# A change to a kernel

A Trainium2 kernel in Tile. Each change is traced through the code before it is run; then its result is given, and at the end why.

## The inputs

From the reference program:

~~~python
kernel_name = 'mk_xattn_seq_d1_seqx_r2_ee4a18'
_drawn_inputs = setup_inputs
def setup_inputs(seed: int=0):
    np.random.seed(seed)
    _w = jnp.asarray
    def _rec_inputs():
        import jax
        import jax.numpy as jnp
        _rk = jax.random.key(seed)
        x = 7.22e-05 + 1 * jax.random.normal(jax.random.fold_in(_rk, 1), (32, 512, 512), jnp.float32)
        _lenS = 512 - jax.random.randint(jax.random.fold_in(_rk, 7), (32,), 0, max(1, 512 // 4) + 1, jnp.int32)
        _lenS2 = 77 - jax.random.randint(jax.random.fold_in(_rk, 8), (32,), 0, max(1, 77 // 4) + 1, jnp.int32)
        _ctx_1024P = jax.random.normal(jax.random.fold_in(_rk, 11), (32, 16, 512), jnp.float32)
        _ctx_1024c = jax.random.dirichlet(jax.random.fold_in(_rk, 511), 0.3 * jnp.ones((16,), jnp.float32), (32, 77))
        _ctx_1024t = jnp.einsum('bsk,bkd->bsd', _ctx_1024c, _ctx_1024P)
        _ctx_1024t = _ctx_1024t * jax.lax.rsqrt(jnp.mean(jnp.square(_ctx_1024t)) + 1e-12) * 0.953939
        ctx_1024 = 4.13588e-05 + 0.999923 * (_ctx_1024t + 0.3 * jax.random.normal(jax.random.fold_in(_rk, 611), (32, 77, 512), jnp.float32))
        return (x, ctx_1024)
    x, ctx_1024 = _rec_inputs()
    def _L0_xattn_setup():
        import jax, jax.numpy as jnp
        import numpy as np
        EPS = 1e-06
        ROPE_BASE = 10000.0
        def rmsnorm(x, w):
            return x * jax.lax.rsqrt(jnp.mean(x * x, axis=-1, keepdims=True) + EPS) * w
        def rope(t, offset, head_dim):
            T = t.shape[1]
            half = head_dim // 2
            inv_freq = 1.0 / ROPE_BASE ** (jnp.arange(0, half, dtype=jnp.float32) / half)
            pos = jnp.arange(T, dtype=jnp.float32) + offset
            ang = pos[:, None] * inv_freq[None, :]
            cos = jnp.concatenate([jnp.cos(ang), jnp.cos(ang)], axis=-1)[None, :, None, :]
            sin = jnp.concatenate([jnp.sin(ang), jnp.sin(ang)], axis=-1)[None, :, None, :]
            t1, t2 = (t[..., :half], t[..., half:])
            rot = jnp.concatenate([-t2, t1], axis=-1)
            return t * cos + rot * sin
        key = jax.random.key(seed)
        ks = jax.random.split(key, 6)
        B, Td, Te, d = (4, 1024, 1024, 512)
        s = 1.0 / np.sqrt(d)
        return {'x': jax.random.normal(ks[0], (B, Td, d), jnp.float32), 'encoder_out': jax.random.normal(ks[1], (B, Te, d), jnp.float32), 'norm_w': jnp.ones((d,), jnp.float32), 'Wq': jax.random.normal(ks[2], (d, d), jnp.float32) * s, 'Wkv': jax.random.normal(ks[3], (2 * d, d), jnp.float32) * s, 'Wo': jax.random.normal(ks[4], (d, d), jnp.float32) * s, 'decoder_offset': 0}
    _L0_xattn_all = _L0_xattn_setup()
    _L0_xattn_in = {k: v for k, v in _L0_xattn_all.items() if k in ('norm_w', 'Wq', 'Wkv', 'Wo')}
    del _L0_xattn_all
    return {'x': x, 'ctx_1024': ctx_1024, 'L0_xattn_norm_w': _L0_xattn_in['norm_w'], 'L0_xattn_Wq': _L0_xattn_in['Wq'], 'L0_xattn_Wkv': _L0_xattn_in['Wkv'], 'L0_xattn_Wo': _L0_xattn_in['Wo']}
def setup_inputs(seed=0):
    import zlib
    import numpy as np
    out = dict(_drawn_inputs(seed))
    spreads = {'L0_xattn_norm_w': (1.0, 0.2)}
    factors = {}
    for name, (base, spread) in spreads.items():
        noise = np.random.default_rng([zlib.crc32(name.encode()), seed]).standard_normal(out[name].shape)
        drawn = base * np.exp(spread * noise) if base else spread * noise
        out[name] = jnp.asarray(drawn.astype(out[name].dtype))
    for name, factor in factors.items():
        out[name] = (out[name] * factor).astype(out[name].dtype)
    return out
~~~

## The kernel

This version passes the check below.

~~~python
from contextlib import ExitStack
import concourse.bass as bass
import concourse.tile as tile
from concourse import bass_isa, mybir
from concourse._compat import with_exitstack
from concourse.masks import make_identity
F16 = mybir.dt.float16
F32 = mybir.dt.float32
F32R = mybir.dt.float32r
AF = mybir.ActivationFunctionType
ALU = mybir.AluOpType
AX = mybir.AxisListType
PSUM = bass.MemoryType.PSUM
DRAM = bass.MemoryType.DRAM
B, T, D, NK, H, HD = 32, 512, 512, 77, 16, 32
P = 128
NC = D // P
NT = T // P
KP = 78
GB = 6
GROUPS = [(b0, min(GB, B - b0)) for b0 in range(0, B, GB)]
EPS = 1e-6
P_SCALE = 2.0 ** 15
V_SCALE = 2.0 ** 14
SWAP_HALVES = [(i + HD // 2) % HD for i in range(HD)]
@with_exitstack
def xattn_kernel(ctx: ExitStack, tc: tile.TileContext, xT, ctxT, nw, wqT, wkT, wvT, woT,
                 cosq, sinq, cosk, sink, outT):
    nc = tc.nc
    const = ctx.enter_context(tc.tile_pool(name="const", bufs=1))
    dram = ctx.enter_context(tc.tile_pool(name="dram", bufs=1, space=DRAM))
    xp = ctx.enter_context(tc.tile_pool(name="xp", bufs=1))
    ident = const.tile([P, P], F32, name="ident")
    make_identity(nc, ident)
    ones = const.tile([P, 1], F32, name="ones")
    nc.gpsimd.memset(ones, 1.0)
    mhalf = const.tile([P, NT], F32, name="mhalf")
    nc.gpsimd.memset(mhalf, -0.5)
    nw_sb = const.tile([P, NC], F32, name="nw_sb")
    nc.sync.dma_start(nw_sb, nw)
    cq = const.tile([P, T], F32, name="cq")
    sq_ = const.tile([P, T], F32, name="sq_")
    ck = const.tile([P, NK], F32, name="ck")
    sk = const.tile([P, NK], F32, name="sk")
    vinv = const.tile([P, len(GROUPS)], F32, name="vinv")
    wq_h = const.tile([P, NC, D], F32R, name="wq_h")
    wq_l = const.tile([P, NC, D], F32R, name="wq_l")
    wo_h = const.tile([P, NC, D], F32R, name="wo_h")
    wo_l = const.tile([P, NC, D], F32R, name="wo_l")
    kd = dram.tile([P, B, NC, 2 * KP], F32, name="kd")
    vd = dram.tile([B * NK, 2, D], F16, name="vd")
    def split(dst_h, dst_l, src):
        nc.scalar.copy(dst_h, src)
        nc.vector.tensor_tensor(dst_l, src, dst_h, ALU.subtract)
    with tc.tile_pool(name="kvw", bufs=1) as kvw, \
            tc.tile_pool(name="kvs", bufs=2) as kvs, \
            tc.tile_pool(name="kvp", bufs=4, space=PSUM) as kvp:
        wk_h = kvw.tile([P, NC, D], F32R, name="wk_h")
        wk_l = kvw.tile([P, NC, D], F32R, name="wk_l")
        wv_h = kvw.tile([P, NC, D], F32R, name="wv_h")
        wv_l = kvw.tile([P, NC, D], F32R, name="wv_l")
        def load_weight(w, dst_h, dst_l, scaled=False):
            raw = kvs.tile([P, NC, D], F32, name="raw", tag="raw")
            nc.sync.dma_start(raw, w.rearrange("(c p) d -> p c d", p=P))
            for c in range(NC):
                if scaled:
                    nc.vector.tensor_scalar(raw[:, c, :], raw[:, c, :], nw_sb[:, c : c + 1], None, ALU.mult)
                split(dst_h[:, c, :], dst_l[:, c, :], raw[:, c, :])
        def load_ctx(b0, n):
            nt = n * NK
            w = -(-nt // P) * P
            raw = kvs.tile([P, NC, 4 * P], F32, name="craw", tag="craw")
            c_h = kvs.tile([P, NC, 4 * P], F32R, name="c_h", tag="c_h")
            c_l = kvs.tile([P, NC, 4 * P], F32R, name="c_l", tag="c_l")
            nc.sync.dma_start(raw[:, :, :w], ctxT.rearrange("(c p) t -> p c t", p=P)[:, :, b0 * NK : b0 * NK + w])
            for c in range(NC):
                split(c_h[:, c, :w], c_l[:, c, :w], raw[:, c, :w])
            return c_h, c_l
        load_weight(wvT, wv_h, wv_l)
        first = load_ctx(*GROUPS[0])
        load_weight(wkT, wk_h, wk_l)
        nc.sync.dma_start(ck, cosk)
        nc.sync.dma_start(sk, sink)
        nc.sync.dma_start(cq, cosq)
        nc.sync.dma_start(sq_, sinq)
        for gi, (b0, n) in enumerate(GROUPS):
            nt = n * NK
            c_h, c_l = first if gi == 0 else load_ctx(b0, n)
            ntile = -(-nt // P)
            va = kvs.tile([P, 4, D], F32, name="va", tag="va")
            vmax = kvs.tile([P, 4], F32, name="vmax", tag="vmax")
            nc.gpsimd.memset(vmax, 0.0)
            for t in range(ntile):
                rows = min(P, nt - t * P)
                pv = kvp.tile([P, D], F32, name="pv", tag="acc")
                n_mm = 0
                for lh, rh in ((c_h, wv_h), (c_h, wv_l), (c_l, wv_h)):
                    for c in range(NC):
                        nc.tensor.matmul(pv, lh[:, c, t * P : (t + 1) * P], rh[:, c, :],
                                         start=n_mm == 0, stop=n_mm == 3 * NC - 1)
                        n_mm += 1
                nc.scalar.copy(va[:rows, t, :], pv[:rows])
                nc.vector.tensor_reduce(vmax[:rows, t : t + 1], pv[:rows], AX.X, ALU.max, apply_absolute_value=True)
            gm = kvs.tile([P, 1], F32, name="gm", tag="gm")
            nc.vector.tensor_reduce(gm, vmax, AX.X, ALU.max)
            ga = kvs.tile([P, 1], F32, name="ga", tag="ga")
            nc.gpsimd.partition_all_reduce(ga, gm, P, bass_isa.ReduceOp.max)
            nc.vector.tensor_scalar(ga, ga, 1e-30, None, ALU.max)
            vs = kvs.tile([P, 1], F32, name="vs", tag="vs")
            nc.vector.reciprocal(vs, ga)
            nc.vector.tensor_scalar(vs, vs, V_SCALE, None, ALU.mult)
            nc.vector.tensor_scalar(vinv[:, gi : gi + 1], ga, 1.0 / (V_SCALE * P_SCALE), None, ALU.mult)
            for t in range(ntile):
                rows = min(P, nt - t * P)
                v16 = kvs.tile([P, 2, D], F16, name="v16", tag="v16")
                nc.scalar.activation(v16[:rows, 0, :], va[:rows, t, :], AF.Copy, scale=vs[:rows])
                nc.vector.scalar_tensor_tensor(v16[:rows, 1, :], va[:rows, t, :], vs[:rows], v16[:rows, 0, :],
                                               ALU.mult, ALU.subtract)
                r0 = b0 * NK + t * P
                nc.sync.dma_start(vd[r0 : r0 + rows], v16[:rows])
            for g in range(NC):
                pk = kvp.tile([P, D], F32, name="pk", tag="acc")
                n_mm = 0
                for lh, rh in ((wk_h, c_h), (wk_h, c_l), (wk_l, c_h)):
                    for c in range(NC):
                        nc.tensor.matmul(pk[:, :nt], lh[:, c, g * P : (g + 1) * P], rh[:, c, :nt],
                                         start=n_mm == 0, stop=n_mm == 3 * NC - 1)
                        n_mm += 1
                kc = kvs.tile([P, GB, NK], F32, name="kc", tag="kc")
                ks = kvs.tile([P, GB, NK], F32, name="ks", tag="ks")
                kst = kvs.tile([P, GB, 2, KP], F32R, name="kst", tag="kst")
                pk3 = pk[:, :nt].rearrange("p (b k) -> p b k", k=NK)
                nc.vector.tensor_tensor(kc[:, :n], pk3, ck.unsqueeze(1).to_broadcast([P, n, NK]), ALU.mult)
                nc.vector.stream_shuffle(ks[:, :n], pk3, SWAP_HALVES)
                nc.gpsimd.tensor_tensor(ks[:, :n], ks[:, :n], sk.unsqueeze(1).to_broadcast([P, n, NK]), ALU.mult)
                nc.gpsimd.tensor_tensor(kc[:, :n], kc[:, :n], ks[:, :n], ALU.add)
                nc.gpsimd.memset(kst[:, :n, :, NK:KP].bitcast(F32), 0.0)
                nc.scalar.copy(kst[:, :n, 0, :NK], kc[:, :n])
                nc.vector.tensor_tensor(kst[:, :n, 1, :NK], kc[:, :n], kst[:, :n, 0, :NK], ALU.subtract)
                nc.sync.dma_start(kd[:, b0 : b0 + n, g, :],
                                  kst[:, :n].bitcast(F32).rearrange("p b x k -> p b (x k)"))
        load_weight(wqT, wq_h, wq_l, scaled=True)
        load_weight(woT, wo_h, wo_l)
    pers = ctx.enter_context(tc.tile_pool(name="pers", bufs=1))
    wk = ctx.enter_context(tc.tile_pool(name="wk", bufs=2))
    p_q = ctx.enter_context(tc.tile_pool(name="p_q", bufs=1, space=PSUM))
    p_s = ctx.enter_context(tc.tile_pool(name="p_s", bufs=2, space=PSUM))
    p_av = ctx.enter_context(tc.tile_pool(name="p_av", bufs=1, space=PSUM))
    p_o = ctx.enter_context(tc.tile_pool(name="p_o", bufs=1, space=PSUM))
    kbs, phs, pls = [], [], []
    for i in range(2):
        kb = pers.tile([P, NC, 4, 2 * KP], F32R, name=f"kb{i}")
        nc.gpsimd.memset(kb.bitcast(F32), 0.0)
        kbs.append(kb)
        for lst, nm in ((phs, "ph"), (pls, "pl")):
            t = pers.tile([P, NT, 4, P], F16, name=f"{nm}{i}")
            nc.gpsimd.memset(t, 0.0)
            lst.append(t)
    def batch_prep(b):
        x = xp.tile([P, NC, T], F32, name="x", tag="x", bufs=4)
        nc.sync.dma_start(x, xT[b].rearrange("(c p) t -> p c t", p=P))
        kb = kbs[b % 2]
        for j in range(4):
            nc.sync.dma_start(kb.bitcast(F32)[32 * j : 32 * j + 32, :, j, :], kd[32 * j : 32 * j + 32, b])
        v = wk.tile([NK, 2, D], F16, name="v", tag="v", bufs=2)
        nc.sync.dma_start(v, vd[b * NK : (b + 1) * NK])
        xh = wk.tile([P, NC, T], F32R, name="xh", tag="xh", bufs=1)
        nc.gpsimd.dma_start(xh, x)
        xl = wk.tile([P, NC, T], F32R, name="xl", tag="xl", bufs=1)
        for c in range(NC):
            nc.gpsimd.tensor_tensor(xl[:, c, :], x[:, c, :], xh[:, c, :], ALU.subtract)
        s = wk.tile([P, T], F32, name="s", tag="s", bufs=1)
        sqs = []
        for i in range(2):
            sq = wk.tile([P, 2, T], F32, name=f"sqr{i}", tag=f"sqr{i}", bufs=1)
            nc.scalar.activation(sq, x[:, 2 * i : 2 * i + 2, :], AF.Square)
            sqs.append(sq)
        nc.gpsimd.tensor_tensor(sqs[0], sqs[0], sqs[1], ALU.add)
        nc.gpsimd.tensor_tensor(s, sqs[0][:, 0, :], sqs[0][:, 1, :], ALU.add)
        ss = p_q.tile([P, T], F32, name="ss", tag="q")
        for t in range(NT):
            nc.tensor.matmul(ss[:, t : t + 1], s[:, t * P : (t + 1) * P], ones, start=True, stop=True)
        ms = wk.tile([P, NT], F32, name="ms", tag="ms")
        nc.vector.tensor_scalar(ms, ss[:, :NT], 1.0 / D, EPS, ALU.mult, ALU.add)
        rs = wk.tile([P, NT], F32, name="rs", tag="rs")
        nc.gpsimd.tensor_tensor(rs, ms, mhalf, ALU.pow)
        rb = p_q.tile([P, T], F32, name="rb", tag="q")
        for t in range(NT):
            nc.tensor.matmul(rb[:, t * P : (t + 1) * P], rs[:, t : t + 1].to_broadcast([P, P]), ident,
                             is_transpose=True, start=True, stop=True)
        cs = wk.tile([P, T], F32, name="cs", tag="cs")
        sn = wk.tile([P, T], F32, name="sn", tag="sn")
        nc.vector.tensor_tensor(cs, rb, cq, ALU.mult)
        nc.vector.tensor_tensor(sn, rb, sq_, ALU.mult)
        return x, xh, xl, cs, sn, kb, v
    def step_a(b, g, prep):
        x, xh, xl, cs, sn, kb, v = prep
        pq = p_q.tile([P, T], F32, name="pq", tag="q")
        n_mm = 0
        for lh, rh in ((wq_h, xh), (wq_l, xh), (wq_h, xl)):
            for c in range(NC):
                nc.tensor.matmul(pq, lh[:, c, g * P : (g + 1) * P], rh[:, c, :],
                                 start=n_mm == 0, stop=n_mm == 3 * NC - 1)
                n_mm += 1
        qc = wk.tile([P, T], F32, name="qc", tag="qc")
        qs = wk.tile([P, T], F32, name="qs", tag="qs")
        nc.vector.stream_shuffle(qs, pq, SWAP_HALVES)
        nc.vector.tensor_tensor(qc, pq, cs, ALU.mult)
        nc.gpsimd.tensor_tensor(qs, qs, sn, ALU.mult)
        nc.gpsimd.tensor_tensor(qc, qc, qs, ALU.add)
        qh = wk.tile([P, T], F32R, name="qh", tag="qh")
        ql = wk.tile([P, T], F32R, name="ql", tag="ql")
        nc.scalar.copy(qh, qc)
        nc.gpsimd.tensor_tensor(ql, qc, qh, ALU.subtract)
        i = (b * NC + g) % 2
        e = wk.tile([P, NT, 4, NK], F32, name="e", tag="e")
        nm = wk.tile([P, NT, 4], F32, name="nm", tag="nm")
        sm = wk.tile([P, NT, 4], F32, name="sm", tag="sm")
        for t in range(NT):
            ps = p_s.tile([P, 4, KP], F32, name="ps", tag="s")
            qt = slice(t * P, (t + 1) * P)
            nc.tensor.matmul(ps, qh[:, qt], kb[:, g, :, :KP], start=True, stop=False)
            nc.tensor.matmul(ps, qh[:, qt], kb[:, g, :, KP:], start=False, stop=False)
            nc.tensor.matmul(ps, ql[:, qt], kb[:, g, :, :KP], start=False, stop=True)
            nc.vector.tensor_reduce(nm[:, t, :], ps[:, :, :NK], AX.X, ALU.max, negate=True)
            for j in range(4):
                nc.scalar.activation(e[:, t, j, :], ps[:, j, :NK], AF.Exp, bias=nm[:, t, j : j + 1],
                                     accum_out=sm[:, t, j : j + 1])
        r = wk.tile([P, NT, 4], F32, name="r", tag="r")
        nc.vector.reciprocal(r, sm)
        e3 = e.rearrange("p t j k -> p (t j) k")
        nc.vector.scalar_tensor_tensor(e3, e3, P_SCALE,
                                       r.rearrange("p t j -> p (t j)").unsqueeze(2).to_broadcast([P, NT * 4, NK]),
                                       ALU.mult, ALU.mult)
        ph, pl = phs[i], pls[i]
        ph3 = ph.rearrange("p t j k -> p (t j) k")[:, :, :NK]
        pl3 = pl.rearrange("p t j k -> p (t j) k")[:, :, :NK]
        nc.scalar.copy(ph3, e3)
        nc.vector.tensor_tensor(pl3, e3, ph3, ALU.subtract)
        th = wk.tile([P, NT, 4, P], F16, name="th", tag="th")
        tl = wk.tile([P, NT, 4, P], F16, name="tl", tag="tl")
        for dst, src in ((th, ph), (tl, pl)):
            nc.sync.dma_start_transpose(dst.rearrange("k t j q -> k (t j) q"),
                                        src.rearrange("p t j k -> p (t j k)"))
        return th, tl
    def step_b(b, g, prep, pt, po):
        x, v = prep[0], prep[6]
        th, tl = pt
        av = p_av.tile([P, T], F32, name="av", tag="av")
        for k, (vi, t) in enumerate(((0, th), (1, th), (0, tl))):
            for j in range(4):
                h = 4 * g + j
                nc.tensor.matmul(av[32 * j : 32 * j + 32, :], v[:, vi, h * HD : (h + 1) * HD], t[:NK, :, j, :],
                                 start=k == 0, stop=k == 2)
        inv = vinv[:, b // GB : b // GB + 1]
        ah = wk.tile([P, T], F32R, name="ah", tag="ah")
        al = wk.tile([P, T], F32R, name="al", tag="al")
        nc.scalar.activation(ah, av, AF.Copy, scale=inv)
        nc.vector.scalar_tensor_tensor(al, av, inv, ah, ALU.mult, ALU.subtract)
        for m in range(NC):
            ms = slice(m * P, (m + 1) * P)
            nc.tensor.matmul(po[m], wo_h[:, g, ms], ah, start=g == 0, stop=False)
            nc.tensor.matmul(po[m], wo_l[:, g, ms], ah, start=False, stop=False)
            nc.tensor.matmul(po[m], wo_h[:, g, ms], al, start=False, stop=g == NC - 1)
        if g == NC - 1:
            o = outT[b].rearrange("(m p) t -> p m t", p=P)
            for m in range(NC):
                nc.vector.tensor_tensor(x[:, m, :], x[:, m, :], po[m], ALU.add)
                nc.sync.dma_start(o[:, m, :], x[:, m, :])
    po = None
    for b in range(B):
        prep = batch_prep(b)
        po = [p_o.tile([P, T], F32, name=f"po{m}", tag=f"po{m}") for m in range(NC)]
        for g in range(NC):
            pt = step_a(b, g, prep)
            step_b(b, g, prep, pt, po)
def _rope_tables(n, scale):
    import numpy as np
    half = HD // 2
    inv = (np.float32(1.0) / np.float32(10000.0) ** (np.arange(half, dtype=np.float32) / np.float32(half))).astype(np.float32)
    ang = np.arange(n, dtype=np.float32)[None, :] * inv[:, None]
    c, s = np.cos(ang).astype(np.float32), np.sin(ang).astype(np.float32)
    cos = np.tile(np.concatenate([c, c], 0), (P // HD, 1))
    sin = np.tile(np.concatenate([-s, s], 0), (P // HD, 1))
    return (cos * np.float32(scale)).astype(np.float32), (sin * np.float32(scale)).astype(np.float32)
def kernel(x, ctx_1024, L0_xattn_norm_w, L0_xattn_Wq, L0_xattn_Wkv, L0_xattn_Wo):
    import numpy as np
    import concourse.bacc as bacc
    from concourse.bass_utils import run_bass_kernel_spmd
    x, c, w = np.asarray(x), np.asarray(ctx_1024), np.asarray(L0_xattn_norm_w)
    wq, wkv, wo = np.asarray(L0_xattn_Wq), np.asarray(L0_xattn_Wkv), np.asarray(L0_xattn_Wo)
    ntok = GROUPS[-1][0] * NK + -(-GROUPS[-1][1] * NK // P) * P
    ctxT = np.zeros((D, ntok), np.float32)
    ctxT[:, : B * NK] = c.reshape(B * NK, D).T
    cosq, sinq = _rope_tables(T, 1.0)
    cosk, sink = _rope_tables(NK, 1.0 / np.sqrt(HD))
    arrays = {
        "xT": np.ascontiguousarray(x.transpose(0, 2, 1)),
        "ctxT": ctxT,
        "nw": np.ascontiguousarray(w.reshape(NC, P).T),
        "wqT": np.ascontiguousarray(wq.T),
        "wkT": np.ascontiguousarray(wkv[:D].T),
        "wvT": np.ascontiguousarray(wkv[D:].T),
        "woT": np.ascontiguousarray(wo.T),
        "cosq": cosq, "sinq": sinq, "cosk": cosk, "sink": sink,
    }
    nc = bacc.Bacc("TRN2", target_bir_lowering=False, num_devices=1)
    args = [nc.dram_tensor(f"in_{k}", a.shape, F32, kind="ExternalInput").ap() for k, a in arrays.items()]
    out = nc.dram_tensor("outT", (B, D, T), F32, kind="ExternalOutput").ap()
    with tile.TileContext(nc) as tc:
        xattn_kernel(tc, *args, out)
    r = run_bass_kernel_spmd(nc, [{f"in_{k}": a for k, a in arrays.items()}], core_ids=[0])
    return np.ascontiguousarray(r.results[0]["outT"].transpose(0, 2, 1))
~~~

## The check

Each version is built for the chip and then run in the instruction-level simulator with its race detector on. The run must end, and the outputs must be finite and agree with the reference within bounds. A version can fail by a data race, a semaphore race, a deadlock, NaN or inf, wrong values, a read of memory that it has not written, or a refusal by the build. The simulator fills memory that was never written with NaN and refuses most reads of bytes that still belong to an earlier tile. Tile gives a tile its slot at its first write; tiles of one tag take their slots in the order in which the code first writes them, while other ready work may be reordered; a deadlock over slots is found when the kernel is built.

## Change 1, to the kernel above

~~~diff
--- before.py
+++ after.py
@@ -143,10 +143,10 @@
         load_weight(woT, wo_h, wo_l)
     pers = ctx.enter_context(tc.tile_pool(name="pers", bufs=1))
     wk = ctx.enter_context(tc.tile_pool(name="wk", bufs=2))
-    p_q = ctx.enter_context(tc.tile_pool(name="p_q", bufs=1, space=PSUM))
-    p_s = ctx.enter_context(tc.tile_pool(name="p_s", bufs=2, space=PSUM))
+    p_q = ctx.enter_context(tc.tile_pool(name="p_q", bufs=2, space=PSUM))
+    p_s = ctx.enter_context(tc.tile_pool(name="p_s", bufs=3, space=PSUM))
     p_av = ctx.enter_context(tc.tile_pool(name="p_av", bufs=1, space=PSUM))
-    p_o = ctx.enter_context(tc.tile_pool(name="p_o", bufs=1, space=PSUM))
+    p_o = ctx.enter_context(tc.tile_pool(name="p_o", bufs=2, space=PSUM))
     kbs, phs, pls = [], [], []
     for i in range(2):
         kb = pers.tile([P, NC, 4, 2 * KP], F32R, name=f"kb{i}")
@@ -156,63 +156,66 @@
             t = pers.tile([P, NT, 4, P], F16, name=f"{nm}{i}")
             nc.gpsimd.memset(t, 0.0)
             lst.append(t)
-    def batch_prep(b):
-        x = xp.tile([P, NC, T], F32, name="x", tag="x", bufs=4)
-        nc.sync.dma_start(x, xT[b].rearrange("(c p) t -> p c t", p=P))
+    xs, xhs, xls, rss, vts, qhs, qls, pts, ahs, als = ({} for _ in range(10))
+    def load_x(b):
+        xs[b] = [xp.tile([P, 2, T], F32, name="x", tag="x", bufs=5) for _ in range(2)]
+        for i in range(2):
+            nc.sync.dma_start(xs[b][i], xT[b].rearrange("(c p) t -> p c t", p=P)[:, 2 * i : 2 * i + 2, :])
+    def load_kv(b):
         kb = kbs[b % 2]
         for j in range(4):
             nc.sync.dma_start(kb.bitcast(F32)[32 * j : 32 * j + 32, :, j, :], kd[32 * j : 32 * j + 32, b])
         v = wk.tile([NK, 2, D], F16, name="v", tag="v", bufs=2)
         nc.sync.dma_start(v, vd[b * NK : (b + 1) * NK])
-        xh = wk.tile([P, NC, T], F32R, name="xh", tag="xh", bufs=1)
-        nc.gpsimd.dma_start(xh, x)
-        xl = wk.tile([P, NC, T], F32R, name="xl", tag="xl", bufs=1)
-        for c in range(NC):
-            nc.gpsimd.tensor_tensor(xl[:, c, :], x[:, c, :], xh[:, c, :], ALU.subtract)
-        s = wk.tile([P, T], F32, name="s", tag="s", bufs=1)
+        vts[b] = v
+    def split_x(b, i):
+        xh = wk.tile([P, 2, T], F32R, name="xh", tag="xh", bufs=4)
+        xl = wk.tile([P, 2, T], F32R, name="xl", tag="xl", bufs=4)
+        nc.gpsimd.dma_start(xh, xs[b][i])
+        for c in range(2):
+            nc.gpsimd.tensor_tensor(xl[:, c, :], xs[b][i][:, c, :], xh[:, c, :], ALU.subtract)
+        xhs[b, i], xls[b, i] = xh, xl
+    def rms(b):
         sqs = []
         for i in range(2):
-            sq = wk.tile([P, 2, T], F32, name=f"sqr{i}", tag=f"sqr{i}", bufs=1)
-            nc.scalar.activation(sq, x[:, 2 * i : 2 * i + 2, :], AF.Square)
+            sq = wk.tile([P, 2, T], F32, name="sqr", tag="sqr", bufs=2)
+            nc.scalar.activation(sq, xs[b][i], AF.Square)
+            nc.gpsimd.tensor_tensor(sq[:, 0, :], sq[:, 0, :], sq[:, 1, :], ALU.add)
             sqs.append(sq)
-        nc.gpsimd.tensor_tensor(sqs[0], sqs[0], sqs[1], ALU.add)
-        nc.gpsimd.tensor_tensor(s, sqs[0][:, 0, :], sqs[0][:, 1, :], ALU.add)
-        ss = p_q.tile([P, T], F32, name="ss", tag="q")
+        s = sqs[0][:, 0, :]
+        nc.gpsimd.tensor_tensor(s, s, sqs[1][:, 0, :], ALU.add)
+        ss = p_o.tile([P, T], F32, name="ss", tag="po")
         for t in range(NT):
             nc.tensor.matmul(ss[:, t : t + 1], s[:, t * P : (t + 1) * P], ones, start=True, stop=True)
         ms = wk.tile([P, NT], F32, name="ms", tag="ms")
         nc.vector.tensor_scalar(ms, ss[:, :NT], 1.0 / D, EPS, ALU.mult, ALU.add)
-        rs = wk.tile([P, NT], F32, name="rs", tag="rs")
+        rs = wk.tile([P, NT], F32, name="rs", tag="rs", bufs=3)
         nc.gpsimd.tensor_tensor(rs, ms, mhalf, ALU.pow)
-        rb = p_q.tile([P, T], F32, name="rb", tag="q")
-        for t in range(NT):
-            nc.tensor.matmul(rb[:, t * P : (t + 1) * P], rs[:, t : t + 1].to_broadcast([P, P]), ident,
-                             is_transpose=True, start=True, stop=True)
-        cs = wk.tile([P, T], F32, name="cs", tag="cs")
-        sn = wk.tile([P, T], F32, name="sn", tag="sn")
-        nc.vector.tensor_tensor(cs, rb, cq, ALU.mult)
-        nc.vector.tensor_tensor(sn, rb, sq_, ALU.mult)
-        return x, xh, xl, cs, sn, kb, v
-    def step_a(b, g, prep):
-        x, xh, xl, cs, sn, kb, v = prep
+        rss[b] = rs
+    def q_proj(n):
+        b, g = divmod(n, NC)
         pq = p_q.tile([P, T], F32, name="pq", tag="q")
         n_mm = 0
-        for lh, rh in ((wq_h, xh), (wq_l, xh), (wq_h, xl)):
-            for c in range(NC):
-                nc.tensor.matmul(pq, lh[:, c, g * P : (g + 1) * P], rh[:, c, :],
-                                 start=n_mm == 0, stop=n_mm == 3 * NC - 1)
-                n_mm += 1
+        for i in range(2):
+            for lh, rh in ((wq_h, xhs[b, i]), (wq_l, xhs[b, i]), (wq_h, xls[b, i])):
+                for c in range(2):
+                    nc.tensor.matmul(pq, lh[:, 2 * i + c, g * P : (g + 1) * P], rh[:, c, :],
+                                     start=n_mm == 0, stop=n_mm == 3 * NC - 1)
+                    n_mm += 1
         qc = wk.tile([P, T], F32, name="qc", tag="qc")
         qs = wk.tile([P, T], F32, name="qs", tag="qs")
         nc.vector.stream_shuffle(qs, pq, SWAP_HALVES)
-        nc.vector.tensor_tensor(qc, pq, cs, ALU.mult)
-        nc.gpsimd.tensor_tensor(qs, qs, sn, ALU.mult)
+        nc.vector.tensor_tensor(qc, pq, cq, ALU.mult)
+        nc.gpsimd.tensor_tensor(qs, qs, sq_, ALU.mult)
         nc.gpsimd.tensor_tensor(qc, qc, qs, ALU.add)
         qh = wk.tile([P, T], F32R, name="qh", tag="qh")
         ql = wk.tile([P, T], F32R, name="ql", tag="ql")
         nc.scalar.copy(qh, qc)
         nc.gpsimd.tensor_tensor(ql, qc, qh, ALU.subtract)
-        i = (b * NC + g) % 2
+        qhs[n], qls[n] = qh, ql
+    def scores(n):
+        b, g = divmod(n, NC)
+        qh, ql, kb, rs = qhs.pop(n), qls.pop(n), kbs[b % 2], rss[b]
         e = wk.tile([P, NT, 4, NK], F32, name="e", tag="e")
         nm = wk.tile([P, NT, 4], F32, name="nm", tag="nm")
         sm = wk.tile([P, NT, 4], F32, name="sm", tag="sm")
@@ -223,29 +226,31 @@
             nc.tensor.matmul(ps, qh[:, qt], kb[:, g, :, KP:], start=False, stop=False)
             nc.tensor.matmul(ps, ql[:, qt], kb[:, g, :, :KP], start=False, stop=True)
             nc.vector.tensor_reduce(nm[:, t, :], ps[:, :, :NK], AX.X, ALU.max, negate=True)
+            nc.vector.tensor_scalar(nm[:, t, :], nm[:, t, :], rs[:, t : t + 1], None, ALU.mult)
             for j in range(4):
                 nc.scalar.activation(e[:, t, j, :], ps[:, j, :NK], AF.Exp, bias=nm[:, t, j : j + 1],
-                                     accum_out=sm[:, t, j : j + 1])
+                                     scale=rs[:, t : t + 1], accum_out=sm[:, t, j : j + 1])
         r = wk.tile([P, NT, 4], F32, name="r", tag="r")
         nc.vector.reciprocal(r, sm)
         e3 = e.rearrange("p t j k -> p (t j) k")
         nc.vector.scalar_tensor_tensor(e3, e3, P_SCALE,
                                        r.rearrange("p t j -> p (t j)").unsqueeze(2).to_broadcast([P, NT * 4, NK]),
                                        ALU.mult, ALU.mult)
-        ph, pl = phs[i], pls[i]
+        ph, pl = phs[n % 2], pls[n % 2]
         ph3 = ph.rearrange("p t j k -> p (t j) k")[:, :, :NK]
         pl3 = pl.rearrange("p t j k -> p (t j) k")[:, :, :NK]
-        nc.scalar.copy(ph3, e3)
+        nc.gpsimd.tensor_scalar(ph3, e3, 1.0, 0.0, ALU.mult, ALU.add)
         nc.vector.tensor_tensor(pl3, e3, ph3, ALU.subtract)
         th = wk.tile([P, NT, 4, P], F16, name="th", tag="th")
         tl = wk.tile([P, NT, 4, P], F16, name="tl", tag="tl")
         for dst, src in ((th, ph), (tl, pl)):
             nc.sync.dma_start_transpose(dst.rearrange("k t j q -> k (t j) q"),
                                         src.rearrange("p t j k -> p (t j k)"))
-        return th, tl
-    def step_b(b, g, prep, pt, po):
-        x, v = prep[0], prep[6]
-        th, tl = pt
+        pts[n] = th, tl
+    def values(n):
+        b, g = divmod(n, NC)
+        th, tl = pts.pop(n)
+        v = vts[b]
         av = p_av.tile([P, T], F32, name="av", tag="av")
         for k, (vi, t) in enumerate(((0, th), (1, th), (0, tl))):
             for j in range(4):
@@ -253,27 +258,50 @@
                 nc.tensor.matmul(av[32 * j : 32 * j + 32, :], v[:, vi, h * HD : (h + 1) * HD], t[:NK, :, j, :],
                                  start=k == 0, stop=k == 2)
         inv = vinv[:, b // GB : b // GB + 1]
-        ah = wk.tile([P, T], F32R, name="ah", tag="ah")
-        al = wk.tile([P, T], F32R, name="al", tag="al")
+        ah = wk.tile([P, T], F32R, name="ah", tag="ah", bufs=6)
+        al = wk.tile([P, T], F32R, name="al", tag="al", bufs=6)
         nc.scalar.activation(ah, av, AF.Copy, scale=inv)
         nc.vector.scalar_tensor_tensor(al, av, inv, ah, ALU.mult, ALU.subtract)
-        for m in range(NC):
-            ms = slice(m * P, (m + 1) * P)
-            nc.tensor.matmul(po[m], wo_h[:, g, ms], ah, start=g == 0, stop=False)
-            nc.tensor.matmul(po[m], wo_l[:, g, ms], ah, start=False, stop=False)
-            nc.tensor.matmul(po[m], wo_h[:, g, ms], al, start=False, stop=g == NC - 1)
-        if g == NC - 1:
-            o = outT[b].rearrange("(m p) t -> p m t", p=P)
-            for m in range(NC):
-                nc.vector.tensor_tensor(x[:, m, :], x[:, m, :], po[m], ALU.add)
-                nc.sync.dma_start(o[:, m, :], x[:, m, :])
-    po = None
-    for b in range(B):
-        prep = batch_prep(b)
-        po = [p_o.tile([P, T], F32, name=f"po{m}", tag=f"po{m}") for m in range(NC)]
+        ahs[n], als[n] = ah, al
+    def out_proj(b, m):
+        po = p_o.tile([P, T], F32, name="po", tag="po")
+        ms = slice(m * P, (m + 1) * P)
         for g in range(NC):
-            pt = step_a(b, g, prep)
-            step_b(b, g, prep, pt, po)
+            ah, al = ahs[NC * b + g], als[NC * b + g]
+            nc.tensor.matmul(po, wo_h[:, g, ms], ah, start=g == 0, stop=False)
+            nc.tensor.matmul(po, wo_l[:, g, ms], ah, start=False, stop=False)
+            nc.tensor.matmul(po, wo_h[:, g, ms], al, start=False, stop=g == NC - 1)
+        x = xs[b][m // 2][:, m % 2, :]
+        nc.vector.tensor_tensor(x, x, po, ALU.add)
+        nc.sync.dma_start(outT[b, ms, :], x)
+    N = B * NC
+    LQ, LA, LO = 2, 2, 1
+    load_x(0)
+    load_kv(0)
+    split_x(0, 0)
+    split_x(0, 1)
+    rms(0)
+    for n in range(-LQ, N + LA + LO + NC):
+        b, g = divmod(n, NC)
+        if 0 <= n < N:
+            scores(n)
+        if 0 <= n - LA < N:
+            values(n - LA)
+        if 0 <= n + LQ < N:
+            q_proj(n + LQ)
+        if 0 <= n - LA - LO - NC + 1 < N:
+            out_proj(*divmod(n - LA - LO - NC + 1, NC))
+        b, g = divmod(n + LQ + NC, NC)
+        if 0 < b < B:
+            if g == 0:
+                load_x(b)
+                rms(b)
+            elif g == 1:
+                load_kv(b)
+            elif g == 2:
+                split_x(b, 0)
+            else:
+                split_x(b, 1)
 def _rope_tables(n, scale):
     import numpy as np
     half = HD // 2
~~~

### Trace

1. The diff, hunk by hunk.
 - PSUM pools: `p_q` goes from 1 to 2, `p_s` from 2 to 3, and `p_o` from four tags of one slot to one tag `po` with 2.
 - `batch_prep` is cut into `load_x` (tag `x`, [P,2,T], bufs=5, two tiles a batch), `load_kv`, `split_x` (tags `xh`, `xl`, bufs=4) and `rms` (tag `sqr`; `ss` now in `p_o` tag `po`; `rs` bufs=3). The broadcast `rb`, `cs`, `sn` disappear.
 - `q_proj` rotates with `cq`, `sq_` unnormalised.
 - `scores` multiplies `nm` by `rs` and gives Exp `scale=rs[...]`. `ph3` is now written by GpSimd.
 - `values` stores `ah`, `al` with bufs=6.
 - `out_proj(b, m)` opens its own `po` and updates half `m // 2` of x.
 - The driver is a skewed loop over n from -2 to 134, with LQ=2, LA=2, LO=1.

2. PSUM space. Every tile is one bank: `q` 2, `s` 3 (4*78*4 = 1248 bytes, one bank), `av` 1, `po` 2. That is 8 of 8 banks, so the build has room.

3. SBUF space, bytes per partition.
 - const: four weights 32768; `cq`, `sq_` 4096; `ident` 512; `ck`, `sk` 2*308 padded to 640; small tiles about 160. Total about 38176.
 - xp: 5*4096 = 20480.
 - pers: `kb` 4*4*156*4 = 9984 twice, 19968; `ph`, `pl` 4*4096 = 16384. Total 36352.
 - wk: `v` 4096; `xh`, `xl` 32768; `sqr` 8192; `qc`, `qs`, `qh`, `ql` 16384; `e` 9856; `th`, `tl` 16384; `ah`, `al` 24576; `nm`, `sm`, `r`, `ms`, `rs` about 550. Total about 112806.
 - Sum about 207814, against about 208 KiB = 212992 usable. It fits with about 5 KB left.

4. Is the moved normalisation right? The rotation is linear and rs depends on the token only. The token is the partition of `ps`, and `rs[:, t : t + 1]` is [P,1] for that same token block. Exp gets rs*score + (-max*rs), and rs is positive, so the maximum remains the maximum. The values agree. The mixed read of x by `rms` and `split_x` precedes the x update in `out_proj`.

5. Operands. `nc.gpsimd.tensor_scalar(ph3, e3, ...)` touches SBUF only, on both sides. `rms` uses GpSimd on SBUF only; `ss` in PSUM is read by VectorE. The ScalarE scale is a [P,1] pointer, which the engine takes. Nothing illegal shows here.

6. kb and v. `load_kv(b)` runs at n = 4b-5, after `scores(4b-5)`, the last reader of `kbs[b % 2]` for batch b-2. That is in order. The v slot of b-2 is still read by `values(4b-6)` and `values(4b-5)` at n = 4b-4 and 4b-3. The v load merely has to wait: those values need only `pts` already produced by earlier scores, so no cycle arises from v alone.

7. xh and xl. `split_x(b,0)` at n = 4b-4 reuses the tile of (b-2,0), last read by `q_proj(4b-5)` at n = 4b-7. This is free. rs(b) at n = 4b-6 takes the slot of b-3, last read by scores at n = 4b-9. Also free.

8. ah and al. Tile k+6 takes the slot of tile k. For batch 0, ah(6) is wanted at n=8, while ah(0) is last read by `out_proj(0,3)` at n=9. Does `out_proj(0,3)` need values(6)? It reads `ahs[0..3]` only, so later ready work can pass the waiting activation. Not a cycle through ah alone; the `po` order must be checked too.

9. x slots: how long is each half live? `load_x(b)` is written at n = 4b-6 (batch 0 ahead of the loop). The last accessors are in `out_proj`: `nc.vector.tensor_tensor(x, x, po, ALU.add)` and the output DMA. `out_proj(b, m)` runs at n = 4b+m+6, so half 0 ends with m=1 at n = 4b+7 and half 1 with m=3 at n = 4b+9. Numbering the x tiles in code order: batch 0 is 0,1; batch 1 is 2,3; batch 2 is 4,5. With bufs=5, tiles 0 to 4 get slots at once. Tile 5 (batch 2, half 1) must wait until a slot is given back. Tile 0 is the first that can be, and its last accessor is in `out_proj(0,1)` at n=7. Tiles 1 to 4 are released later still.

10. Can that wait be served? At n=2, `divmod(2+6, 4)` = (2,0), so `load_x(2)` and `rms(2)` are written. `rms(2)` squares both halves, adds them with `nc.gpsimd.tensor_tensor(s, s, sqs[1][:, 0, :], ALU.add)`, and its matmul writes `ss = p_o.tile(..., tag="po")`. So the first write of ss(2) needs x tile 5.
 First writes in tag `po`, in code order: ss(0) before the loop, ss(1) at n=-2, ss(2) at n=2, then po(0,0) at n=6, ss(3) at n=6, and po(0,1) at n=7.
 Tiles of one tag are first written in that order, so po(0,0) and po(0,1) come after ss(2). A free second bank does not help, since the order of first writes bars them.
 The chain: ss(2) needs x tile 5; tile 5 needs tile 0 released; tile 0 needs the add of `out_proj(0,1)`; that needs po(0,1); po(0,1) comes after ss(2). The circle is closed, and all its links are fixed by the code.

11. Could other reordering avoid it? The x add in `out_proj(0,1)` reads `po`, so it cannot run before its matmuls. `xs[0][0]` is also read by the m=1 column, so it is not released after m=0. No other tag can lend a slot. The steady state is worse: x(b,0) wants the slot of (b-3,1), freed only by `out_proj(b-3,3)`, again after ss(b) in tag `po`. Eight tiles can be live in the written order against 5 slots.

12. Before the change, `ss` was in `p_q`, and x had 4 slots, one a batch, with the whole batch written before the next, so neither half of this cycle was present.

13. Weighing. Arithmetic, space, operand rules, kb, v and ah all hold. The x and `po` slot orders form a cycle at batch 2 that does not depend on timing, and it is met while slots are assigned, before any value exists. The forecast is a slot deadlock found at the build.

Verdict before the run: it deadlocks (chance of passing: 5 in 100).

### Result

The version deadlocked.

~~~text
DeadlockException: Deadlock detected!
Tile x_1678 (needed by I-1680, InstDMACopy from kernel.py::163) is waiting for a slot of tag 'x' (without tag= or offset=, a tile's tag is its name) of pool 'xp' (bufs=5); all of that tag's slots are held by x_1317, x_1318, x_1376, x_1377, x_1677.
Tile pq_2298 (needed by I-2299, InstMatmult from kernel.py::202) is waiting for a slot of tag 'q' of pool 'p_q' (bufs=2); all of that tag's slots are held by pq_2058, pq_2185.
Tile v_2227 (needed by I-2228, InstDMACopy from kernel.py::169) is waiting for a slot of tag 'v' (without tag= or offset=, a tile's tag is its name) of pool 'wk' (bufs=2); all of that tag's slots are held by v_1423, v_1793.
Tile ah_2294 (needed by I-2296, InstActivation from kernel.py::263) is waiting for a slot of tag 'ah' (without tag= or offset=, a tile's tag is its name) of pool 'wk' (bufs=6); all of that tag's slots are held by ah_1650, ah_1762, ah_1860, ah_1957, ah_2054, ah_2181.
Tile av_2393 (needed by I-2394, InstMatmult from kernel.py::258) is waiting for a slot of tag 'av' (without tag= or offset=, a tile's tag is its name) of pool 'p_av' (bufs=1); all of that tag's slots are held by av_2281.
If the tiles on a line above must be live at the same time, raise bufs= for their tag or give some of them another tag.
  line 338, in kernel: with tile.TileContext(nc) as tc:
~~~

## Trying a fix

Step 10 found it: x_1678 is tile 5, batch 2's second half, blocked by x_1317, x_1318, x_1376, x_1377 and x_1677. A repair must stop `ss` preceding `po` in one tag; `p_q` orders it only against projections that the awaited release does not need.

~~~diff
--- before.py
+++ after.py
@@ -185,5 +185,5 @@
         s = sqs[0][:, 0, :]
         nc.gpsimd.tensor_tensor(s, s, sqs[1][:, 0, :], ALU.add)
-        ss = p_o.tile([P, T], F32, name="ss", tag="po")
+        ss = p_q.tile([P, T], F32, name="ss", tag="q")
         for t in range(NT):
             nc.tensor.matmul(ss[:, t : t + 1], s[:, t * P : (t + 1) * P], ones, start=True, stop=True)
~~~

In tag `q`, ss(b) follows pq(4b-4). Its x half waits for `out_proj(b-2, 1)`, which needs only projections up to pq(4b-5), all earlier, so no circle remains; the five `x` slots stay. PSUM remains at 8 banks and SBUF is unchanged. Projections after ss(b) may wait, but the awaited output needs none of them. The residual risk is wrong values, not yet tested because the build stopped first. Chance of passing: 88 in 100.

The patched version passed the check.

The pass confirms that moving `ss` to tag `q` breaks the circle with five x slots kept; the patched version was not run on a chip. The patch cures the fault for the check. One phrase is too wide: "only against projections that the awaited release does not need". The needed ones, up to pq(4b-5), share the tag too, but precede ss(b). "A repair must stop `ss` preceding `po` in one tag" is too strict: eight `x` slots, the count of step 10 or 11 for the written order, would also break the circle, though three more slots of 4096 bytes exceed the 5 KB that step 3 leaves. Given up is some freedom of order: pq(4b-3) must follow ss(b), which waits for x.

## Why change 1 failed

The rule that decides the case is in the check's text: tiles of one tag are first written in code order, so a free second `po` bank could not let po(0,0) pass ss(2). Before the change, `ss` used tag `q`, each `po{m}` had a tag of its own, and each batch was written through its x update before the next batch's preparation. The patched version restores the first of these.

On a chip. The build stops while the instructions are being ordered, so no program exists and nothing reaches a chip.

The trace in hindsight. The forecast was right. Steps 9 and 10 decided it. The message confirms the first half, with five holders and one waiter. It shows no `po` line, but the order rule and the printed loop give step 10's link, and the patched version bears it out: its one changed line takes `ss` out of tag `po`, and it passes with five x slots. Under this check the pass also settles the doubts about ah, v, PSUM space, SBUF space and the moved normalisation, since all of those lines are unchanged. The message's ah_2294, after six held tiles, fits ah(6) of step 8.

To carry over. When a change skews a loop into stages or lets two kinds of tile share a tag, list that tag's first writes in code order. Then check that no earlier one needs a slot of another tag that only a later one's consumer releases.
